# A change to a kernel

A Trainium2 kernel in raw Bass. Each change is traced through the code before it is run; then its result is given, and at the end why.

## The inputs

From the reference program:

~~~python
kernel_name = 'mk_macaron_d1_jaxref_r4_9a4957'
~~~

The reference program's inputs, by name, type and shape:

~~~text
L0_attn_x: float32 [4, 1024, 256]
L0_attn_ln_w: float32 [256]
L0_attn_ln_b: float32 [256]
L0_attn_W_in: float32 [256, 1120]
L0_attn_conv_w: float32 [4, 1, 544]
L0_attn_conv_b: float32 [544]
L0_attn_A_log: float32 [64]
L0_attn_Dp: float32 [64]
L0_attn_dt_bias: float32 [64]
L0_attn_rms_w: float32 [512]
L0_attn_W_out: float32 [512, 256]
L0_ffn_router_w: float32 [8, 256]
L0_ffn_w1: float32 [8, 256, 512]
L0_ffn_w2: float32 [8, 512, 256]
~~~

## The kernel

This version passes the check below. Parts that the changes do not touch are left out, as marked.

~~~python
import math
from contextlib import ExitStack
import concourse.bass as bass
from concourse import mybir
F32, F16, U8 = mybir.dt.float32, mybir.dt.float16, mybir.dt.uint8
U32, I32 = mybir.dt.uint32, mybir.dt.int32
ALU = mybir.AluOpType
ACT = mybir.ActivationFunctionType
AX = mybir.AxisListType
ds = bass.ds
P = 128
B, T, D = 4, 1024, 256
E, HID = 8, 512
QT = P // B
NT = B * T // P
KD, KH = D // P, HID // P
HT = NT // 2
CAP = HT * P + P
# ... lines 19 to 21 left out
WN = E * KD * HID
# ... lines 23 to 25 left out
DI, DS_, DC, NH = 512, 16, 4, 64
# ... lines 27 to 29 left out
GT_, NG = 4, 8
HG = NG // 2
PACK, THREE = 8, 3
XIN, YB, HB = 8, 3, 3
ROW = 2 * D + 6
SPARE = TILES - 2 * HT
NTAKE = 4
# ... lines 37 to 66 left out
def build(nc, a, out):
    with ExitStack() as ctx:
        def sb(name, shape, dt=F32):
            return ctx.enter_context(nc.sbuf_tensor(name, shape, dt))
        def sem(name):
            return ctx.enter_context(nc.semaphore(name))
        banks = [ctx.enter_context(nc.psum_tensor(f"bank{i}", [P, 512], F32)) for i in range(6)]
# ... lines 74 to 77 left out
        halves = [weights[:, i * 2 * WN:(i + 1) * 2 * WN].bitcast(F16) for i in range(4)]
# ... lines 79 to 86 left out
        ident16, before16, ones16, upto16, past16, chunk16 = (cst16[:, i * P:(i + 1) * P] for i in range(6))
        mv = sb("mv", [P, 2 * NT])
        var = sb("var", [P, NT])
        rstd = sb("rstd", [P, NT])
# ... lines 91 to 93 left out
        ychosen = nc.dram_tensor("ychosen", (2 * NT * P + 2 * P * 2 * TILES, D), F32, kind="Internal").ap()
        arena = sb("arena", [P, ARENA])
        lake = sb("lake", [P, LAKE])
        used = [0]
        def carve(cols, dt=F32, rows=P, of=arena):
            n = cols * (1 if dt != F16 else 0) or cols // 2
            at, used[0] = used[0], used[0] + n
            assert used[0] <= (ARENA if of is arena else LAKE), used[0]
            v = of[0:rows, at:at + n]
            return v if dt == F32 else v.bitcast(dt)
        past = carve(NS * E, of=lake)
        used[0] = 0
        xh = [carve(2 * D, of=lake) for p in range(4)]
        drow32 = [carve(GT_ * ROW // 2, of=lake) for p in range(2)]
        xT = [carve(2 * 2 * D, F16, of=lake) for p in range(2)]
        drow32 += [carve(GT_ * ROW // 2, of=lake) for p in range(2)]
        drow = [t.bitcast(F16) for t in drow32]
        rwf = sb("rwf", [P, KD * 2 * E], F16)
# ... lines 112 to 116 left out
        ohb = [sb(f"ohb{p}", [P, GT_ * E], F16) for p in range(2)]
# ... lines 118 to 126 left out
        place = [sb(f"place{p}", [P, 3 * NTAKE]) for p in range(2)]
        wts = sb("wts", [P, 2 * NT])
        zrow = sb("zrow", [P, ROW], F16)
# ... lines 130 to 140 left out
        used[0] = 0
        xTh = [carve(4 * P, F16) for p in range(XIN)]
        tails = carve(XIN * 3)
        xtail = [tails[:, p * 3:(p + 1) * 3].bitcast(F16) for p in range(XIN)]
        hr = [carve(HID) for p in range(2)]
        hq = [carve(HID) for p in range(2)]
        hh = [carve(HID, F16) for p in range(HB)]
        hl = [carve(HID, F16) for p in range(HB)]
        ysb = [carve(D) for p in range(YB)]
        experts_end = used[0]
        used[0] = 0
        stage = [carve(1024) for p in range(NSTAGE)]
        used[0] = 0
        yl = [carve(2 * D, of=lake) for p in range(NYL)]
        yg = [sb(f"yg{p}", [P, 2 * D]) for p in range(2)]
        st = sb("st", [P, 6 * GT_])
        used[0] = 0
        R = carve(NH * QT)
# ... lines 159 to 164 stand in the diff
        used[0] = 0
        U = [carve((NB + 1) * B * (QT + DC - 1), of=lake) for p in range(2)]
        cv = [carve((NB + 1) * P, of=lake) for p in range(2)]
        th = carve((NB + 1) * P, of=lake)
        dtx = [carve(DI, of=lake) for p in range(2)]
        dtxw = carve(DI, of=lake)
        yi = [carve(DI, of=lake) for p in range(2)]
        y1 = carve(DI, of=lake)
        yc = carve(DI, of=lake)
        tz = carve(DI, of=lake)
        gz = [carve(DI, of=lake) for p in range(2)]
        G = carve(DI, of=lake)
        wz = sb("wz", [P, KD * DI])
        wx = sb("wx", [P, KD * DI])
        wbc = sb("wbc", [P, KD * P])
        wdt = sb("wdt", [P, KD * NH])
        wo = sb("wo", [P, NB * D])
        vec = sb("vec", [P, V_OFF[-1]])
        negA = sb("negA", [P, NH])
        xn = sb("xn", [P, D])
        xnT = [sb(f"xnT{p}", [P, D]) for p in range(2)]
# ... lines 186 to 201 left out
        a16 = [sb(f"a16{p}", [P, 2 * NH], F16) for p in range(2)]
# ... lines 203 to 208 left out
        def S(name):
            if name not in s:
                s[name] = sem(name)
            return s[name]
        def hold(eng, name):
            eng.sem_inc(S(f"held_{name}"), 1)
        def until(routing, label):
            for at in routing:
                if at == label:
                    return
        def Xk(k):
            return X[:, ds(k * D, D)] if not isinstance(k, int) else X[:, k * D:(k + 1) * D]
        def tail(t):
            return t[:, 2 * D:ROW].bitcast(F32)
        def row(t, k, n):
            return t[:, ds(k * n, n)]
        xv = a["x"].rearrange("b (k t) d -> k b t d", t=QT)
        ov = out.rearrange("b (k t) d -> k b t d", t=QT)
        NCHUNK = E
        def sync_load(sp):
# ... lines 229 to 231 left out
            def groups_of_x(first, n):
                for g in range(first, first + n):
                    for b in range(B):
                        sp.dma_start(X[b * QT:(b + 1) * QT, g * GT_ * D:(g + 1) * GT_ * D].rearrange("t (k d) -> t k d", d=D),
# ... lines 236 to 239 left out
            groups_of_x(0, HG)
            n = 0
            for v in views:
                for c in range(NCHUNK):
                    if n == NSTAGE:
                        groups_of_x(HG, HG)
# ... lines 246 to 250 left out
        def weight_part(k):
            n, j = k // 2, k % 2
            w, at = (w1, w2)[n // NCHUNK], (n % NCHUNK) * 1024 + j * 512
            return n, w["h"][:, at:at + 512], w["l"][:, at:at + 512], stage[n % NSTAGE][:, j * 512:(j + 1) * 512]
        def split_high(act, k):
            n, hi, lo, raw = weight_part(k)
            act.wait_ge(S(f"stage_in{n % NSTAGE}"), 16 * (n // NSTAGE + 1))
            act.activation(hi, raw, ACT.Copy, scale=WSCALE).then_inc(S("high_done"), 1)
        def split_low(dve, k):
            n, hi, lo, raw = weight_part(k)
            dve.wait_ge(S("high_done"), k + 1)
            m = dve.scalar_tensor_tensor(out=lo, in0=raw, scalar=WSCALE, in1=hi, op0=ALU.mult, op1=ALU.subtract)
# ... lines 263 to 268 stand in the diff
                dve.wait_ge(S("const_in"), 48)
                dve.wait_ge(S("rw_high"), 1)
# ... lines 271 to 275 left out
            def stats(g):
# ... lines 277 to 280 left out
                for j in range(GT_):
                    m = dve.bn_stats(st[:, j * 6:(j + 1) * 6], Xk(g * GT_ + j))
                chain.link(m)
                for j in range(GT_):
                    m = dve.bn_aggr(row(mv, g * GT_ + j, 2), st[:, j * 6:(j + 1) * 6])
                chain.link(m)
                v = mv[:, :].rearrange("p (k two) -> p k two", two=2)[:, g * GT_:(g + 1) * GT_, 1]
                dve.tensor_scalar(row(var, g, GT_), v, EPS, None, ALU.add).then_inc(S("var"), 1)
            def norm(g):
                dve.wait_ge(S("rstd"), g0 + g + 1)
                for h in range(2):
# ... lines 292 to 306 stand in the diff
            pr4 = prod[:, :].rearrange("p (j two e) -> p j two e", two=2, e=E)
            def choose(g):
                dve.wait_ge(S("logit_ps"), 2 * g0 + pair(g, 1) + 1)
                chain.link(dve.tensor_reduce(lg[:, :].rearrange("p (j e) -> p j e", e=E),
                                          logit_ps.rearrange("p (j two e) -> p j e two", two=2, e=E), AX.X, ALU.add))
                for j in range(GT_):
                    m = dve.max(out=row(mx, j, E), in_=row(lg, j, E))
# ... lines 314 to 316 left out
                for j in range(GT_):
                    chain.link(dve.max_index(row(ix, j, E), row(mx, j, E), row(lg, j, E)))
# ... lines 319 to 322 left out
                                          ixf[:, :].unsqueeze(2).to_broadcast([P, 2 * GT_, E]), ALU.is_equal))
                chain.link(dve.tensor_tensor(ohb[g % 2][:, :].rearrange("p (j e) -> p j e", e=E), oh4[:, :, 0], oh4[:, :, 1],
# ... lines 325 to 331 stand in the diff
                                          counted[p][:, :].unsqueeze(1).to_broadcast([P, GT_, E]), ALU.add))
                dve.tensor_tensor(counted[1 - p][:, :], counted[p][:, :], ranks[:, GT_ * E:(GT_ + 1) * E], ALU.add)\
                    .then_inc(S("counted"), 1)
                for x in range(2):
                    m = dve.tensor_tensor(pr4[:, :, x], oh4[:, :, x], rk4, ALU.mult)
                chain.link(m)
# ... lines 338 to 344 stand in the diff
                p = g % 2
                dve.wait_ge(S("ed"), g0 + g + 1)
# ... lines 347 to 350 left out
            def table(p):
                q = 2 * r + p
                dve.wait_ge(S("counted"), (q + 1) * (HG + 1))
# ... lines 354 to 381 left out
                yield ("table", p, 2)
            start_count()
# ... lines 384 to 408 stand in the diff
                yield ("place", g)
                if r == 0 and g < HG:
                    for k in range(g * 4, g * 4 + 4):
                        split_low(dve, k)
                if g % HG == HG - 1:
                    yield from table(g // HG)
                if g == HG - 1:
# ... lines 416 to 418 left out
                    for late in range(HG + 2, NG):
                        stats(late)
                    yield ("split",)
                if g == HG - 1:
# ... lines 423 to 428 stand in the diff
                act.wait_ge(S("const_in"), 48)
                by_half = rwf[:, :].rearrange("p (c two e) -> p c two e", two=2, e=E)
                act.activation(by_half[:, :, 0], rw[:, :].rearrange("p (c e) -> p c e", e=E), ACT.Copy, scale=WSCALE)\
                    .then_inc(S("rw_high"), 1)
            def turned_rows(g):
# ... lines 434 to 464 stand in the diff
                        split_high(act, k)
                if g + 1 < NG:
                    turned_rows(g + 1)
                if r == 0 and g < HG:
                    for k in range(g * 4 + 2, g * 4 + 4):
                        split_high(act, k)
                yield ("turned", g + 1)
                if r == 0 and g == HG - 1:
# ... lines 473 to 475 left out
        def route_pe(pe, r):
            g0 = r * NG
# ... lines 478 to 514 stand in the diff
                    pe.matmul(to[:, j * E:(j + 1) * E], before16, row(o, j, E), start=j == 0, stop=True)
# ... lines 516 to 530 stand in the diff
                    yield ("logits", g + 1)
        def route_pool(pool, r):
            g0 = r * NG
# ... lines 534 to 536 left out
            def power_of(g):
                pool.wait_ge(S("var"), g0 + g + 1)
                hold(pool, "pool")
                pool.tensor_tensor(row(rstd, g, GT_), row(var, g, GT_), row(mhalf, g, GT_), ALU.pow).then_inc(S("rstd"), 1)
# ... lines 541 to 546 left out
            yield ("power", 1)
            if r == 0:
# ... lines 549 to 552 left out
                pool.tensor_copy(tail(zrow)[:, 0:2], const(C_TOK)[:, 2 * NT:]).then_inc(S("zrow_set"), 1)
                pool.wait_ge(S("zrow_set"), 2)
                spare(0)
            for g in range(NG):
                if g + 2 < HG + 2:
                    power_of(g + 2)
                    yield ("power", g + 2)
                if g == HG:
                    for late in range(HG + 2, NG):
# ... lines 562 to 564 left out
                    yield ("power", NG - 1)
                pool.wait_ge(S("slot"), g0 + g + 1)
                pool.wait_ge(S("lo"), 2 * g0 + pair(g, 1) + 1)
                pool.wait_ge(S("tok"), g0 + g + 1)
                hold(pool, "pool")
# ... lines 570 to 576 stand in the diff
            eng.wait_ge(S("pad"), q + 1)
            for e in experts:
                at = eng.value_load(padi[q % 2][0:1, e:e + 1], min_val=0, max_val=(E - 1) * CAP + HT * P)
                eng.dma_start(disp[q % 2][ds(at, P), :], zrow[:, :]).then_inc(S("padded"), 16)
# ... lines 581 to 601 left out
        def experts_sync(sp, r, turns=()):
            words = {}
            for s in range(2 * TILES):
# ... lines 605 to 610 left out
                at = first_row(sp, words, q, t)
                if t == 0:
                    sp.wait_ge(S("padded"), 16 * E * (q + 1))
                    sp.wait_ge(S(f"spare{p}"), 16 * SPARE)
                    for j in range(HG):
                        sp.wait_ge(S(f"scat_{j}"), 16 * 2 * GT_ * (q + 1))
# ... lines 617 to 623 left out
                sp.dma_start(xTh[i].rearrange("p (c t) -> p c t", t=P), disp[p][ds(at, P), 0:2 * D], transpose=True)\
                    .then_inc(S(f"xin_{i}"), 16)
                if not pool_tail(q, t):
                    sp.dma_start(xtail[i], disp[p][ds(at, P), 2 * D:ROW]).then_inc(S(f"xin_{i}"), 16)
                if s in SP_TURNS and r == 0:
                    until(turns, SP_TURNS[s])
# ... lines 630 to 633 left out
        POOL_AT = {5 + i * 29 // 31: ("sent", HG + i // (2 * GT_), i % (2 * GT_)) for i in range(2 * GT_ * HG)}
        POOL_TURNS = {50: ("choice", 0, 0), 52: ("choice", 0, 1), 54: ("choice", 1, 0), 57: ("deviation", 0), 58: ("choice", 1, 1),
                      62: ("choice", 2, 0), 68: ("deviation", 1), 71: ("choice", 2, 1)}
        def experts_store(pool, r, routing, turns=()):
            until(routing, ("power", NG - 1))
            words = {}
            for s in range(2 * TILES):
                q, t, n = 2 * r + s // TILES, s % TILES, 2 * r * TILES + s
                if t + XIN < TILES and pool_tail(q, t + XIN):
                    if t == 0:
                        pool.wait_ge(S("table"), q + 1)
                        pool.wait_ge(S("padded"), 16 * E * (q + 1))
                        for j in range(HG):
                            pool.wait_ge(S(f"scat_{j}"), 16 * 2 * GT_ * (q + 1))
                    at = first_row(pool, words, q, t + XIN)
# ... lines 649 to 664 left out
        def experts_pe(pe, r, routing, turns=()):
# ... lines 666 to 734 left out
        def experts_act(act, r, routing, turns=()):
# ... lines 736 to 752 left out
            def yout(s):
# ... lines 754 to 757 left out
                act.activation(ysb[n % YB][:, :], down_ps(n), ACT.Copy).then_inc(S("ysb"), 1)
# ... lines 759 to 777 left out
        def experts_dve(dve, r, routing, chain, turns=()):
            def take(q, t0):
# ... lines 780 to 792 left out
                other, at, pad = pl[:, 0:w], pl[:, NTAKE:NTAKE + w], pl[:, 2 * NTAKE:2 * NTAKE + w]
# ... lines 794 to 797 left out
                dve.tensor_tensor(didx[:, t0 % NIDX:t0 % NIDX + w], at, pad, ALU.add).then_inc(S("didx"), 1)
            def low(n):
# ... lines 800 to 882 left out
        def mamba_dve(dve, routing, chain):
# ... lines 884 to 906 left out
            def stats(k):
# ... lines 908 to 913 left out
            def norm(k):
                dve.wait_ge(S("m_ra"), k + 1)
                after(dve, "m_xm", k)
                dve.tensor_scalar(xn[:, :], Xk(k), ma[:, 6:7], ma[:, 11:12], ALU.subtract, ALU.mult).then_inc(S("m_xn"), 1)
                dve.tensor_scalar(ma[:, 12:13], ma[:, 10:11], 1.0, None, ALU.add).then_inc(S("m_shift"), 1)
                dve.scalar_tensor_tensor(out=ma[:, 13:14], in0=ma[:, 6:7], scalar=-1.0, in1=ma[:, 10:11],
                                         op0=ALU.mult, op1=ALU.mult).then_inc(S("m_shift"), 1)
# ... lines 921 to 961 left out
            def pairs(k):
                dve.wait_ge(S("m_cbp"), k + 1)
                dve.tensor_tensor(cb[k % 2][:, :], cb_ps, const(C_QM), ALU.mult).then_inc(S("m_cb"), 1)
            def stepped(k):
                p = k % 2
                dve.wait_ge(S("m_xsp"), k + 1)
                dve.tensor_tensor(by_head(dtx[p][:, :]), by_head(banks[4][:, :]), heads(dt_[p][:, :], HP), ALU.mult)\
                    .then_inc(S("m_dtx"), 1)
            def gate_in(k):
                dve.wait_ge(S("m_tz"), k + 1)
                dve.scalar_tensor_tensor(out=gz[k % 2][:, :], in0=tz[:, :], scalar=1.0, in1=banks[3][:, :],
                                         op0=ALU.add, op1=ALU.mult).then_inc(S("m_gz"), 1)
            def carried(k):
                after(dve, "m_car", 16 * k)
                dve.wait_ge(S("m_inter"), k + 1)
                dve.wait_ge(S("m_ee"), k + 1)
                dve.tensor_tensor(by_head(yc[:, :]), by_head(across), heads(ee[:, 0:NH], HP), ALU.mult)\
                    .then_inc(S("m_yi"), 1)
            def weighted(k):
                dve.wait_ge(S("m_ee"), k + 1)
# ... lines 982 to 984 left out
            def faded(k):
                dve.wait_ge(S("m_inter"), k + 1)
                dve.wait_ge(S("m_ee"), k + 1)
# ... lines 988 to 991 left out
            def decays(k, g):
                dve.wait_ge(S("m_L"), 4 * k + g + 1)
                dve.wait_ge(S("m_cb"), k + 1)
# ... lines 995 to 997 left out
            def gate(k):
                p = k % 2
                dve.wait_ge(S("m_sum"), 16 * (k + 1))
                dve.wait_ge(S("m_gz"), k + 1)
                dve.tensor_tensor(G[:, :], yi[p][:, :], gz[p][:, :], ALU.mult).then_inc(S("m_G"), 1)
            for i in range(FIRST, LAST):
# ... lines 1004 to 1007 left out
                if inside(i + 2):
                    stats(i + 2)
                    yield ("stats", i + 2)
# ... lines 1011 to 1016 left out
                if inside(i + 2):
                    norm(i + 2)
                    yield ("norm", i + 2)
                if inside(i):
                    decays(i, 2)
# ... lines 1022 to 1029 stand in the diff
                    silu(i + 1)
                    masked(i + 1)
                    own_batch(i + 1)
                    yield ("masked", i + 1)
                if inside(i + 2):
                    steps(i + 2)
                    yield ("steps", i + 2)
# ... lines 1037 to 1044 stand in the diff
            def deviation(k):
                pool.wait_ge(S("m_va"), k + 1)
                hold(pool, "pool")
# ... lines 1048 to 1057 left out
            def add_out(k):
                pool.wait_ge(S("m_x"), k + 1)
                pool.wait_ge(S("m_xm"), k + 1)
                pool.dma_start(Xk(k), xo[k % 2][:, :], accum_op=ALU.add).then_inc(S("m_xout"), 16)
# ... lines 1062 to 1074 left out
            def add_choice(k, j):
                pool.wait_ge(S("m_yg"), 2 * k + j + 1)
                after(pool, "m_xsum", 16 * (2 * k + j))
                pool.dma_start(Xk(k), yg[k % 2][:, j * D:(j + 1) * D], accum_op=ALU.add).then_inc(S("m_xsum"), 16)
            for i in range(FIRST, LAST):
# ... lines 1080 to 1091 left out
                if inside(i + 3):
                    add_choice(i + 3, 1)
                    yield ("choice", i + 3, 1)
# ... lines 1095 to 1106 stand in the diff
            def load(k):
                after(sp, "m_xsum", 32 * (k - 1))
                sp.dma_start(yg[k % 2][:, :], chosen(k)).then_inc(S(f"yg_{k % 2}"), 16)
            def spread(k):
# ... lines 1111 to 1113 left out
                after(sp, "m_intra", k)
# ... lines 1115 to 1125 left out
            yield from mamba_load(sp)
# ... lines 1127 to 1140 left out
        def mamba_act(act, routing):
# ... lines 1142 to 1145 left out
            for j in range(HG):
                act.wait_ge(S(f"scat_{j}"), 16 * 2 * GT_ * 2)
            yield ("setup",)
            def choices(k):
                p = k % 2
                act.wait_ge(S(f"yg_{p}"), 16 * (k // 2 + 1))
                for j in range(2):
                    act.activation(yg[p][:, j * D:(j + 1) * D], yg[p][:, j * D:(j + 1) * D], ACT.Identity,
                                   scale=row(wts, 2 * k + j, 1)).then_inc(S("m_yg"), 1)
            def sums(k):
                act.wait_ge(S("m_ep"), k + 1)
                after(act, "m_Hd", k)
                act.activation(ee[:, :], sums_ps, ACT.Exp, scale=1.0 / ASCALE).then_inc(S("m_ee"), 1)
            def decays(k, g):
                act.wait_ge(S("m_Lp"), 4 * k + g + 1)
                if g == 0:
                    after(act, "m_intra", k)
                act.activation(by_heads(g), banks[5 - g % 2][:, :].rearrange("p (t h) -> p h t", h=NH), ACT.Exp, scale=1.0 / ASCALE)\
# ... lines 1164 to 1167 left out
            def turned_gate(k):
                act.wait_ge(S("m_GTp"), k + 1)
                after(act, "m_o", k)
                act.activation(GT[:, :], banks[1][:, :], ACT.Copy).then_inc(S("m_GT"), 1)
            def gate_in(k):
# ... lines 1173 to 1175 left out
                act.activation(tz[:, :], banks[3][:, :], ACT.Tanh, scale=0.5).then_inc(S("m_tz"), 1)
            def shifted(k):
                act.wait_ge(S("m_shift"), 2 * (k + 1))
                act.activation(Xk(k), Xk(k), ACT.Identity, scale=ma[:, 12:13], bias=ma[:, 13:14]).then_inc(S("m_xm"), 1)
# ... lines 1180 to 1186 left out
            def out_of_heads(k):
                after(act, "m_yw", 64 * k)
                act.wait_ge(S("m_intra"), k + 1)
                act.activation(y1[:, :].rearrange("t (b r e) -> t r b e", b=B, e=HP),
                               banks[6][:, :].rearrange("t (r b e) -> t r b e", b=B, e=HP), ACT.Copy).then_inc(S("m_y1"), 1)
# ... lines 1192 to 1197 left out
            def steps(k):
# ... lines 1199 to 1201 left out
                act.activation(v_[:, :], v_ps, ACT.Copy).then_inc(S("m_v"), 1)
# ... lines 1203 to 1215 left out
            def channels_bc(k):
# ... lines 1217 to 1219 left out
                act.activation(cv[p][:, NB * P:], banks[2][:, 0:P], ACT.Identity, scale=vc(V_CW, NB * DC + DC - 1, 1),
                               bias=vc(V_CB, NB, 1))
                act.activation(taps(p, DC - 1, QT)[:, NB], banks[2][:, 0:P].rearrange("p (b t) -> p b t", t=QT),
                               ACT.Copy).then_inc(S("m_Ub"), 1)
            def channels(k):
# ... lines 1225 to 1228 left out
                for j in range(NB):
                    act.activation(cv[p][:, j * P:(j + 1) * P], banks[1][:, j * P:(j + 1) * P], ACT.Identity,
                                   scale=vc(V_CW, j * DC + DC - 1, 1), bias=vc(V_CB, j, 1))
                act.activation(taps(p, DC - 1, QT)[:, 0:NB], banks[1][:, :].rearrange("p (j b t) -> p j b t", b=B, t=QT),
                               ACT.Copy).then_inc(S("m_U"), 1)
            def spread_c(k):
# ... lines 1235 to 1237 left out
                act.activation(cm[k % 2][n:2 * n, :], cm[k % 2][0:n, :], ACT.Copy).then_inc(S("m_cm"), 1)
            def finish(k):
# ... lines 1240 to 1242 left out
                act.activation(xo[k % 2][:, :], banks[5][:, 0:D], ACT.Identity, scale=mss[:, 2:3]).then_inc(S("m_x"), 1)
            def skipped(k):
                act.wait_ge(S("m_xdp"), k + 1)
                after(act, "m_G", k - 1)
                act.activation(yi[k % 2][:, :], banks[3][:, :], ACT.Copy).then_inc(S("m_yd"), 1)
            def state(k):
                act.wait_ge(S("m_sp"), k + 1)
                after(act, "m_state", 16 * k)
                act.activation(hn[:, :], banks[7][:, 0:DI // 2], ACT.Copy).then_inc(S("m_hn"), 1)
            def turned_b(k):
                act.wait_ge(S("m_cbp"), k + 1)
                act.wait_ge(S("m_cb"), k + 1)
                act.activation(bt[k % 2][:, :], bt_ps, ACT.Copy).then_inc(S("m_bt"), 1)
            for i in range(FIRST, LAST):
# ... lines 1257 to 1275 left out
                if inside(i + 2):
                    shifted(i + 2)
                    yield ("shifted", i + 2)
                    normed(i + 2)
                    last_taps(i + 2)
# ... lines 1281 to 1286 stand in the diff
                    tanh_conv(i + 1)
                    yield ("tanh", i + 1)
                if inside(i + 2):
# ... lines 1290 to 1296 left out
                if inside(i + 2):
                    channels(i + 2)
# ... lines 1299 to 1306 stand in the diff
            pe.wait_ge(S("m_wo"), 2 * NB)
            def proj(o, w, n, lo, xp, tokens_first, last=True):
                for c in range(KD):
                    x = xnT[xp][:, c * P:(c + 1) * P]
                    ww = w[:, c * n + lo:c * n + lo + (n if tokens_first else P)]
                    m = pe.matmul(o, x if tokens_first else ww, ww if tokens_first else x, start=c == 0,
                                  stop=last and c == KD - 1)
                return m
            def sums(k):
                p = k % 2
                pe.wait_ge(S("m_a"), 2 * (k + 1))
                after(pe, "m_ee", k)
                pe.wait_ge(S("m_v"), k + 1)
                pe.wait_ge(S("m_xnT"), k + 1)
                for r in range(2):
                    rows = slice(r * B * DS_, (r + 1) * B * DS_)
                    for n in range(2):
                        part = a16[p][:, n * NH + r * NH // 2:n * NH + (r + 1) * NH // 2]
                        pe.matmul(sums_ps[rows, 2 * NH:], chunk16[:, rows], part, start=n == 0, stop=n == 1)
# ... lines 1326 to 1329 left out
            def inter(k):
# ... lines 1331 to 1333 left out
                for r in range(2):
                    rows = slice(r * B * DS_, (r + 1) * B * DS_)
                    m = pe.matmul(across[:, r * DI // 2:(r + 1) * DI // 2], cm[k % 2][rows, :], Hs[rows, :], start=True, stop=True)
                m.then_inc(S("m_inter"), 1)
            def decays(k, g):
# ... lines 1339 to 1341 left out
                elif g == 1:
# ... lines 1343 to 1345 left out
                for t in range(g * TG, (g + 1) * TG):
                    o = banks[5 - g % 2][:, (t - g * TG) * NH:(t - g * TG + 1) * NH]
# ... lines 1348 to 1350 left out
            def state(k):
                pe.wait_ge(S("m_yi"), k + 1)
                pe.wait_ge(S("m_dtxw"), k + 1)
                pe.wait_ge(S("m_bt"), k + 1)
                for r in range(2):
                    m = pe.matmul(banks[7][r * B * DS_:(r + 1) * B * DS_, 0:DI // 2], bt[k % 2][:, :],
                                  dtxw[:, r * DI // 2:(r + 1) * DI // 2], start=True, stop=True)
                m.then_inc(S("m_sp"), 1)
            def gate_in(k):
                pe.wait_ge(S("m_yd"), k + 1)
                proj(banks[3][:, :], wz, DI, 0, k % 2, True).then_inc(S("m_z"), 1)
            def turned_gate(k):
# ... lines 1363 to 1365 left out
                for j in range(NB):
                    m = pe.transpose(banks[1][:, j * P:(j + 1) * P], G[:, j * P:(j + 1) * P], ident)
# ... lines 1368 to 1389 left out
            def project_bc(k):
                pe.wait_ge(S("m_xnT"), k + 1)
                after(pe, "m_Ub", k)
                after(pe, "m_cb", k - 1)
                after(pe, "m_bt", k - 1)
                proj(banks[2][:, 0:P], wbc, P, 0, k % 2, False).then_inc(S("m_bcp"), 1)
            def project_in(k):
# ... lines 1397 to 1399 left out
                for j in range(NB):
                    m = proj(banks[1][:, j * P:(j + 1) * P], wx, DI, j * P, k % 2, False)
                m.then_inc(S("m_up"), 1)
            def intra(k):
# ... lines 1404 to 1409 left out
                for r in range(NH // 4):
                    for j in range(4):
                        h = j * (NH // 4) + r
                        m = pe.matmul(banks[6][j * QT:(j + 1) * QT, r * B * HP:(r + 1) * B * HP], by_t[:, h], by_b[:, h],
                                      start=True, stop=True)
                m.then_inc(S("m_intra"), 1)
            def turned_channels(k):
# ... lines 1417 to 1420 left out
                for j in range(NB):
                    m = pe.transpose(banks[4][:, j * P:(j + 1) * P], th[:, j * P:(j + 1) * P], ident)
                m.then_inc(S("m_xsp"), 1)
            def pairs(k):
                n = B * DS_
                pe.wait_ge(S("m_g"), 2 * (k + 1))
                after(pe, "m_cb", k)
                after(pe, "m_bt", k)
# ... lines 1429 to 1433 left out
            def skipped(k):
                after(pe, "m_gz", k)
                for j in range(NB):
                    m = pe.matmul(banks[3][:, j * P:(j + 1) * P], th[:, j * P:(j + 1) * P], diagD[:, j * P:(j + 1) * P],
# ... lines 1438 to 1440 left out
            for i in range(FIRST, LAST):
# ... lines 1442 to 1454 left out
                if inside(i - 1):
                    project_out(i - 1)
# ... lines 1457 to 1462 stand in the diff
                    project_steps(i + 2)
                    project_bc(i + 2)
                    project_in(i + 2)
                    yield ("projected", i + 2)
                if inside(i + 1):
                    turned_channels(i + 1)
# ... lines 1469 to 1475 stand in the diff
            sync_load(sp)
            turns = mamba_sync(sp)
            experts_sync(sp, 0, turns)
            until(turns, None)
# ... lines 1480 to 1482 left out
        def _(act):
            routing = route_act(act, 0)
            later = route_act(act, 1)
            turns = mamba_act(act, later)
            experts_act(act, 0, routing, turns)
            until(turns, None)
# ... lines 1489 to 1491 left out
        def _(pool):
            routing = route_pool(pool, 0)
            later = route_pool(pool, 1)
            turns = mamba_pool(pool, later)
            experts_store(pool, 0, routing, turns)
            until(turns, None)
            experts_store(pool, 1, later)
        @block.vector
        def _(dve):
            chain = Chain(dve, S("chain"))
            routing = route_dve(dve, 0, chain)
            later = route_dve(dve, 1, chain)
            turns = mamba_dve(dve, later, chain)
            experts_dve(dve, 0, routing, chain, turns)
            until(turns, None)
# ... lines 1507 to 1509 left out
        def _(pe):
            routing = route_pe(pe, 0)
            later = route_pe(pe, 1)
            turns = mamba_pe(pe, later)
            experts_pe(pe, 0, routing, turns)
            until(turns, None)
            experts_pe(pe, 1, later)
def constants():
# ... lines 1518 to 1521 left out
    parts = {
# ... lines 1523 to 1529 left out
        C_TOK: np.stack([2 * (p + P * np.arange(NT + 1)[None, :]), (p >= 0) & (np.arange(NT + 1)[None, :] == NT)],
# ... lines 1531 to 1540 left out
def kernel(**inputs):
# ... lines 1542 to 1550 left out
    rows = [np.broadcast_to(g[n], (P, NH)) for n in ("attn_dt_bias", "attn_A_log")]
# ... lines 1552 to 1569 left out
~~~

## The check

Each version is built for the chip and then run in the instruction-level simulator with its race detector on. The run must end, and the outputs must be finite and agree with the reference within bounds. A version can fail by a data race, a semaphore race, a deadlock, NaN or inf, wrong values, a read of memory that it has not written, or a refusal by the build. The simulator fills memory that was never written with NaN and refuses most reads of bytes that still belong to an earlier tile. The race detector takes semaphore waits and drains, with what follows from them, as order. Queue order serves between TensorE's matmuls and transposes, except in the row-tile case below; on another engine it does not order a compute instruction's write after an earlier compute instruction's read, whatever the distance. It also counts as data races, when nothing orders them, two engines on one PSUM bank and 32-partition quadrant, reads included; two matmuls from different row tiles of one tiling mode into one bank and quadrant; and two Pool instructions in which different Q7 cores both read or both write the same 16 partitions, the cores being counted from each operand's start partition. A wait on an engine's compute instruction covers its earlier compute instructions. Most reads of SBUF or PSUM bytes last written under another tensor's name are refused, padding included.

## Change 1, to the kernel above

~~~diff
--- before.py
+++ after.py
@@ -159,6 +159,10 @@
         bd = carve(NH * B * HP)
         GT = carve(DI)
         xo = [carve(D), sb("xo", [P, D])]
+        first_rows32 = carve(GT_ * ROW // 2)
+        first_rows = first_rows32.bitcast(F16)
+        first_xT = carve(2 * 2 * D, F16)
+        assert used[0] <= experts_end
         used[0] = experts_end
         diagD = carve(DI)
         upto = carve(QT * P, F16)
@@ -263,6 +267,20 @@
             m.then_inc(S("stage_used"), 1)
         def pair(g, h):
             return 2 * g + h
+        def early(r, g):
+            return r == 1 and g < 2
+        def rows32_of(r, g):
+            return first_rows32 if r == 1 and g == 0 else drow32[g % HG]
+        def rows_of(r, g):
+            return first_rows if r == 1 and g == 0 else drow[g % HG]
+        def xh_of(r, g, h):
+            return yg[h][:, :] if r == 1 and g == 0 else xh[pair(g, h) % 4]
+        def xT_of(r, g, h):
+            return first_xT if early(r, g) else xT[h]
+        def turned_ps(r, g, h):
+            return banks[0 if early(r, g) else h][:, :]
+        def ranks_of(r, g):
+            return early_rank_ps if r == 1 and g == 0 else rank_ps
         def route_dve(dve, r, chain):
             g0 = r * NG
             if r == 0:
@@ -292,15 +310,15 @@
                     q = 2 * g0 + pair(g, h)
                     for x in range(2):
                         k = g * GT_ + 2 * h + x
-                        m = dve.tensor_scalar(xh[q % 4][:, x * D:(x + 1) * D], Xk(k), row(mv, k, 2)[:, 0:1], row(rstd, k, 1),
+                        m = dve.tensor_scalar(xh_of(r, g, h)[:, x * D:(x + 1) * D], Xk(k), row(mv, k, 2)[:, 0:1], row(rstd, k, 1),
                                               ALU.subtract, ALU.mult)
                     m.then_inc(S("xh"), 1)
             def low(g):
-                d = drow[g % HG].rearrange("p (j c) -> p j c", c=ROW)
+                d = rows_of(r, g).rearrange("p (j c) -> p j c", c=ROW)
                 for h in range(2):
                     q = 2 * g0 + pair(g, h)
                     dve.wait_ge(S("hi"), q + 1)
-                    dve.tensor_tensor(d[:, 2 * h:2 * h + 2, D:2 * D], xh[q % 4].rearrange("p (j c) -> p j c", c=D),
+                    dve.tensor_tensor(d[:, 2 * h:2 * h + 2, D:2 * D], xh_of(r, g, h).rearrange("p (j c) -> p j c", c=D),
                                       d[:, 2 * h:2 * h + 2, 0:D], ALU.subtract).then_inc(S("lo"), 1)
             oh4 = oh[:, :].rearrange("p (j two e) -> p j two e", two=2, e=E)
             rk4 = rk[:, :].rearrange("p (j e) -> p j e", e=E)
@@ -325,7 +343,7 @@
                                           ALU.add))
                 dve.sem_inc(S("ohb"), 1)
             def place_rows(g):
-                p, ranks = g % 2, rank_ps
+                p, ranks = g % 2, ranks_of(r, g)
                 dve.wait_ge(S("rank_ps"), g0 + g + 1)
                 dve.wait_ge(S("counted"), (2 * r + g // HG) * (HG + 1) + g % HG + 1)
                 chain.link(dve.tensor_tensor(rk4, ranks[:, 0:GT_ * E].rearrange("p (j e) -> p j e", e=E),
@@ -338,7 +356,7 @@
                 chain.link(dve.tensor_reduce(slotf[:, :], prod[:, :].rearrange("p (c e) -> p c e", e=E), AX.X, ALU.add))
                 if g0 + g >= HG:
                     dve.wait_ge(S(f"scat_{g % HG}"), 16 * 2 * GT_ * ((g0 + g) // HG))
-                first = drow32[g % HG].rearrange("p (j c) -> p j c", c=ROW // 2)[:, :, D + 2]
+                first = rows32_of(r, g).rearrange("p (j c) -> p j c", c=ROW // 2)[:, :, D + 2]
                 chain.link(dve.tensor_copy(first, ixf[:, :].rearrange("p (j two) -> p j two", two=2)[:, :, 0]))
                 dve.tensor_copy(sloti[g % HG][:, :], slotf[:, :]).then_inc(S("slot"), 1)
             def weights_of(g):
@@ -384,25 +402,32 @@
             stats(0)
             stats(1)
             yield ("stats", 1)
-            if r:
-                dve.wait_ge(S("m_intra"), NT)
             norm(0)
+            yield ("norm", 0)
             low(0)
+            yield ("low", 0)
             for g in range(NG):
                 if g + 2 < HG + 2:
                     stats(g + 2)
                     yield ("stats", g + 2)
-                if g + 1 < NG:
+                if g + 1 < NG and not early(r, g):
                     norm(g + 1)
                     yield ("norm", g + 1)
                 choose(g)
                 yield ("choose", g)
-                if g == 0:
+                if g == 0 and r:
+                    norm(g + 1)
+                    yield ("norm", g + 1)
+                if g == 0 or early(r, g):
                     place_rows(g)
+                    yield ("placed", g)
+                if g == 1 and r:
+                    norm(g + 1)
+                    yield ("norm", g + 1)
                 if g + 1 < NG:
                     low(g + 1)
                     yield ("low", g + 1)
-                if g:
+                if g and not early(r, g):
                     place_rows(g)
                 if g:
                     weights_of(g - 1)
@@ -423,6 +448,7 @@
                     start_count()
             weights_of(NG - 1)
         logit_ps, rank_ps = banks[2][:, 0:GT_ * 2 * E], banks[3][:, 0:(GT_ + 1) * E]
+        early_rank_ps = banks[2][:, GT_ * 2 * E:GT_ * 2 * E + (GT_ + 1) * E]
         def route_act(act, r):
             g0 = r * NG
             if r == 0:
@@ -434,31 +460,41 @@
                 for h in range(2):
                     q = 2 * g0 + pair(g, h)
                     act.wait_ge(S("xt_ps"), q + 1)
-                    if q >= 2:
+                    if early(r, g):
+                        act.wait_ge(S("logit_ps"), q)
+                    elif q >= 2:
                         act.wait_ge(S("logit_ps"), q - 1)
-                    act.activation(xT[h][:, :], banks[h][:, :].bitcast(F16), ACT.Copy).then_inc(S("xt"), 1)
+                    act.activation(xT_of(r, g, h)[:, :], turned_ps(r, g, h).bitcast(F16), ACT.Copy).then_inc(S("xt"), 1)
             def rows(g):
-                d = drow[g % HG].rearrange("p (j c) -> p j c", c=ROW)
+                if r and g == 1:
+                    act.wait_ge(S("m_intra"), NT)
+                d = rows_of(r, g).rearrange("p (j c) -> p j c", c=ROW)
                 if g0 + g >= HG:
                     act.wait_ge(S(f"scat_{g % HG}"), 16 * 2 * GT_ * ((g0 + g) // HG))
                 for h in range(2):
                     q = 2 * g0 + pair(g, h)
                     act.wait_ge(S("xh"), q + 1)
-                    act.activation(d[:, 2 * h:2 * h + 2, 0:D], xh[q % 4].rearrange("p (j c) -> p j c", c=D), ACT.Copy)\
+                    act.activation(d[:, 2 * h:2 * h + 2, 0:D], xh_of(r, g, h).rearrange("p (j c) -> p j c", c=D), ACT.Copy)\
                         .then_inc(S("hi"), 1)
                 tk = const(C_TOK).rearrange("p (k two) -> p k two", two=2)[:, g * GT_:(g + 1) * GT_]
-                act.activation(drow32[g % HG].rearrange("p (j c) -> p j c", c=ROW // 2)[:, :, D:D + 2], tk, ACT.Copy)\
+                act.activation(rows32_of(r, g).rearrange("p (j c) -> p j c", c=ROW // 2)[:, :, D:D + 2], tk, ACT.Copy)\
                     .then_inc(S("tok"), 1)
             def ratio(g):
                 act.wait_ge(S("dm"), g0 + g + 1)
                 act.activation(ed[g % 2][:, :], dm[g % 2][:, :], ACT.Exp, scale=1.0 / WSCALE).then_inc(S("ed"), 1)
             rows(0)
+            yield ("rows", 0)
             turned_rows(0)
+            yield ("turned", 0)
             for g in range(NG):
+                if g == 0 and r:
+                    ratio(g)
+                    yield ("ratio", g)
                 if g + 1 < NG:
                     rows(g + 1)
                     yield ("rows", g + 1)
-                ratio(g)
+                if g or r == 0:
+                    ratio(g)
                 yield ("ratio", g)
                 if r == 0 and g < HG:
                     for k in range(g * 4, g * 4 + 2):
@@ -478,37 +514,41 @@
             if r == 0:
                 pe.wait_ge(S("const_in"), 48)
                 pe.wait_ge(S("rw_low"), 1)
-            def turned_rows(g):
-                for h in range(2):
+            def turned_rows(g, halves=range(2)):
+                for h in halves:
                     q = 2 * g0 + pair(g, h)
                     pe.wait_ge(S("lo"), q + 1)
-                    if q >= 2:
+                    if early(r, g):
+                        pe.wait_ge(S("xt"), q)
+                    elif q >= 2:
                         pe.wait_ge(S("xt"), q - 1)
-                    to = banks[h][:, :].bitcast(F16)
+                    to = turned_ps(r, g, h).bitcast(F16)
                     for x in range(2):
                         for c in range(2 * KD):
                             at = (2 * h + x) * ROW + c * P
                             m = pe.transpose(to[:, (x * 2 * KD + c) * P:(x * 2 * KD + c + 1) * P],
-                                             drow[g % HG][:, at:at + P], ident16)
+                                             rows_of(r, g)[:, at:at + P], ident16)
                     m.then_inc(S("xt_ps"), 1)
-            def logits(g):
-                for h in range(2):
+            def logits(g, halves=range(2)):
+                for h in halves:
                     q = 2 * g0 + pair(g, h)
                     pe.wait_ge(S("xt"), q + 1)
                     if g0 + g:
                         pe.wait_ge(S("ohb"), g0 + g)
+                    if r and g == 1:
+                        pe.wait_ge(S("slot"), g0 + g)
                     for x in range(2):
                         j = 2 * h + x
                         for c in range(2 * KD):
                             m = pe.matmul(logit_ps[:, j * 2 * E:(j + 1) * 2 * E],
-                                          xT[h][:, (x * 2 * KD + c) * P:(x * 2 * KD + c + 1) * P],
+                                          xT_of(r, g, h)[:, (x * 2 * KD + c) * P:(x * 2 * KD + c + 1) * P],
                                           rwf[:, c % KD * 2 * E:(c % KD + 1) * 2 * E], start=c == 0, stop=c == 2 * KD - 1)
                     m.then_inc(S("logit_ps"), 1)
             def ranks(g):
                 pe.wait_ge(S("ohb"), g0 + g + 1)
                 if g0 + g:
                     pe.wait_ge(S("slot"), g0 + g)
-                o, to = ohb[g % 2], rank_ps
+                o, to = ohb[g % 2], ranks_of(r, g)
                 for j in range(GT_):
                     for i in range(j):
                         pe.matmul(to[:, j * E:(j + 1) * E], ones16, row(o, i, E), start=i == 0, stop=False)
@@ -516,15 +556,31 @@
                 for j in range(GT_):
                     m = pe.matmul(to[:, GT_ * E:(GT_ + 1) * E], ones16, row(o, j, E), start=j == 0, stop=j == GT_ - 1)
                 m.then_inc(S("rank_ps"), 1)
-            turned_rows(0)
-            logits(0)
+            def half_by_half(g):
+                for h in range(2):
+                    turned_rows(g, [h])
+                    yield ("turned half", g, h)
+                    logits(g, [h])
+                    yield ("logits half", g, h)
+            if r:
+                pe.wait_ge(S("m_ee"), NT)
+                pe.wait_ge(S("m_bt"), NT)
+                pe.wait_ge(S("m_cb"), NT)
+                yield from half_by_half(0)
+            else:
+                turned_rows(0)
+                logits(0)
             for g in range(NG):
+                if g == 1 and r:
+                    pe.wait_ge(S("m_gz"), NT)
                 ranks(g)
                 yield ("ranks", g)
-                if g == 0 and r:
+                if g == 1 and r:
                     pe.wait_ge(S("m_GT"), NT)
                     pe.wait_ge(S("m_x"), NT)
-                if g + 1 < NG:
+                if early(r, g + 1):
+                    yield from half_by_half(g + 1)
+                elif g + 1 < NG:
                     turned_rows(g + 1)
                     yield ("turned", g + 1)
                     logits(g + 1)
@@ -570,7 +626,7 @@
                 for i in range(2 * GT_):
                     j = i // 2
                     pool.indirect_dma_start(disp[g // HG], bass.IndirectOffsetOnAxis(ap=sloti[g % HG][:, i:i + 1], axis=0),
-                                            drow[g % HG][:, j * ROW:(j + 1) * ROW], None).then_inc(S(f"scat_{g % HG}"), 16)
+                                            rows_of(r, g)[:, j * ROW:(j + 1) * ROW], None).then_inc(S(f"scat_{g % HG}"), 16)
                     yield ("sent", g, i)
         def pads(eng, q, experts):
             eng.wait_ge(S("zrow_set"), 2)
@@ -1022,8 +1078,10 @@
                     decays(i, 3)
                 if inside(i + 1):
                     yield from conv(i + 1)
+                if i == NT - 2:
+                    until(routing, ("stats", 1))
                 if i == NT - 1:
-                    until(routing, ("stats", 1))
+                    until(routing, ("norm", 1))
                 if inside(i):
                     gate_in(i)
                 if inside(i + 1):
@@ -1037,8 +1095,10 @@
                 if inside(i + 1):
                     pairs(i + 1)
                     stepped(i + 1)
+                if i == NT - 2:
+                    until(routing, ("low", 0))
                 if i == NT - 1:
-                    until(routing, ("place", 0))
+                    until(routing, ("placed", 1))
         def mamba_pool(pool, routing):
             pool.wait_ge(S("m_in"), 16 * 6)
             pool.memset(taps(1, QT, DC - 1), 0.0).then_inc(S("m_zeroed"), 1)
@@ -1095,12 +1155,12 @@
                 if i == OVER:
                     all_stored(pool, 1)
                     pool.memset(bd[:, :], 0.0).then_inc(S("m_zeroed"), 1)
+                if i == NT - 2:
+                    until(routing, ("power", 1))
                 if i == NT - 1:
-                    until(routing, ("power", 1))
+                    until(routing, ("sent", 0, 2 * GT_ - 1))
                 if inside(i):
                     add_turned(i)
-                if i == NT:
-                    until(routing, ("sent", 0, 2 * GT_ - 1))
                 if inside(i - 1):
                     add_out(i - 1)
         def mamba_sync(sp):
@@ -1281,6 +1341,8 @@
                     yield ("normed", i + 2)
                 if inside(i - 1):
                     finish(i - 1)
+                if i == NT - 1:
+                    until(routing, ("turned", 0))
                 if inside(i):
                     out_of_heads(i)
                 if inside(i + 1):
@@ -1299,8 +1361,10 @@
                     yield ("channels", i + 2)
                 if inside(i + 1):
                     turned_b(i + 1)
+                if i == NT - 2:
+                    until(routing, ("rows", 0))
                 if i == NT - 1:
-                    until(routing, ("ratio", 0))
+                    until(routing, ("turned", 1))
         def mamba_pe(pe, routing):
             pe.wait_ge(S("m_in"), 16 * 6)
             pe.wait_ge(S("m_one"), 6)
@@ -1457,6 +1521,8 @@
                 if inside(i + 2):
                     turned_norm(i + 2)
                     yield ("turned_norm", i + 2)
+                if i == NT - 1:
+                    until(routing, ("logits half", 0, 1))
                 if inside(i):
                     intra(i)
                 if inside(i + 2):
@@ -1469,7 +1535,7 @@
                     pairs(i + 1)
                     skipped(i + 1)
                 if i == NT - 1:
-                    until(routing, ("ranks", 0))
+                    until(routing, ("ranks", 1))
         block = ctx.enter_context(nc.Block())
         @block.sync
         def _(sp):
~~~

### Trace

1. The hunks in order.
 - `first_rows32` and `first_xT` are carved in the arena, with an assert.
 - Helpers redirect round 1: group 0 takes `yg` as xh and `first_rows`; groups 0 and 1 take `first_xT` and bank 0; group 0 ranks go to bank 2.
 - `norm`, `low` and `place_rows` use the helpers. The DVE wait `m_intra` NT leaves; `norm`/`place_rows` are reordered for early groups.
 - `early_rank_ps` is bank 2, columns 64..103.
 - ACT: early `logit_ps` wait, `m_intra` wait in `rows(1)`, `ratio(0)` before `rows(1)`.
 - PE: half-by-half transposes and logits, waits on `m_ee`, `m_bt`, `m_cb`, `m_gz`, `slot`; `m_GT`/`m_x` move to g == 1.
 - Pool scatters `rows_of`. The mamba loops get new `until` points at i = 30 and 31.

2. Arena space. Experts: xTh 8*256 = 2048, tails 24, hr 1024, hq 1024, hh 768, hl 768, ysb 768, so `experts_end` = 6424. Mamba: R 2048, bd 64*4*8 = 2048 (HP = 512/64 = 8), GT 512, xo 256, giving 4864. `first_rows32` is 4*518/2 = 1036, ending at 5900; `first_xT` is 512, ending at 6412. The assert holds with 12 columns left.

3. Are the arena bytes free? `first_rows` (4864..5900) lies on the end of hh[2], hl and ysb[0]; `first_xT` on ysb. The round 0 store DMAs of ysb are covered by Pool's `all_stored(pool, 1)` before the memset of `bd`, whose `m_zeroed` precedes the PE's use of bd, and ACT follows mamba results through many waits. In round 1, hl and ysb are rewritten only from tiles whose load follows `sp.wait_ge(S(f"scat_{j}"), 16 * 2 * GT_ * (q + 1))`, at q = 2 that is 384, so the group 0 scatter has read `first_rows`. The PE read `first_xT` before its expert matmuls. All 518 F16 columns per row are written: 0..255 by ACT, 256..511 by `low`, words 256, 257 by tok and 258 by `place_rows`.

4. `yg` as xh. Shape [P, 2D] F32 equals xh. The last mamba users are `choices(31)` and `add_choice(31, 1)` at Pool i = 28. DVE `norm(0)` runs at the end of i = 30, after mamba `stats(31)` at i = 29, which needs X after those adds. Its wait (lines 908 to 913) is left out; the dataflow needs the sum, so nothing printed contradicts the order.

5. Lake overlaps of group 1. Mamba: U 0..1400, cv 1400..2680, th 2680..3320, dtx 3320..4344, dtxw to 4856, yi to 5880, y1 to 6392. xh[2], xh[3] are 1024..2048: U[1], cv[0] and the head of cv[1]. Can `norm(1)` hit DVE's own earlier reads, which queue order does not protect? `conv(31)` and `silu(31)` are at i = 30, before `low(0)`; `choose(0)` then waits `logit_ps`, which follows PE on `lo` from `low(0)`, and links its chain. So those reads are covered, and ACT's tanh read precedes the `silu` result.

6. drow[1] is 3084..4120: th tail, dtx[0], most of dtx[1]. ACT `rows(1)` waits `m_intra` 32, which is PE `intra(31)`, after the PE reads of th in `turned_channels(31)` and `skipped(31)`, and after the DMA that feeds bd. DVE `weighted(31)` reads dtx; its call is in the left-out loop head before `decays(i, 2)`, since every later call is printed, hence before `norm(1)`. ACT waits `xh` from `norm(1)`. The dropped DVE wait is thus replaced. DVE `low(1)` follows `hi`, and `place_rows(1)` follows `low(1)`.

7. Group 2 goes back to normal buffers. Its drow[2] (5144..6180) covers yi[1] and y1, xT[0] covers yi[0]. DVE's last `until` is ("placed", 1), and `norm(2)` comes after that yield, so it runs after `gate(31)`, which waited `m_sum` 512. ACT `rows(2)` waits its `xh`. This closes both.

8. Bank 0 and `first_xT`, q = 16..19. For q = 17 PE waits `xt` ≥ 17, so copy 16 has left bank 0; ACT waits `logit_ps` ≥ 17, so half 16 has read `first_xT`. PE runs logits 16 before transpose 17, so ACT's wait can be met. For q = 20, PE waits only `xt` ≥ 19, but bank 0 was last used by q = 19. PE's `logits(1, [1])` already waited `xt` ≥ 20. That closes it.

9. Mamba's use of bank 0 and 2. Before ("logits half", 0, 1) at i = 31 PE has passed `sums(31)`, `inter(31)`, `state(31)` (all calls lie in the loop head, left out; `state` waits `m_yi` 32), and then `m_ee`, `m_bt`, `m_cb` at 32. Whatever of sums, cb, bt or across sits there has been read. Which bank holds `sums_ps` or `across` is not printed, but each reader is covered. The later mamba work at i = 31 and 32 prints banks 6, 1 and 5, not 0 or 2.

10. Bank 2 shared by logits and ranks. The Trainium skill on PSUM makes two engines in one bank and quadrant a collision even at other columns. `ranks(0)` waits `ohb` 9, after `choose(0)` read logits. `place_rows(0)` reads columns 64..103 before `slot` 9; `logits(1)` waits `slot` ≥ g0+1 = 9. `ranks(1)` moves to bank 3 after `m_gz` 32 and `slot` 9. A `start` there clears bits, not data, and each group ends before the next begins, so rank sums stay.

11. Deadlock, i = 30. DVE `stats(1)` → Pool power(1), before `add_turned(30)` → DVE `norm(0)` after `stepped(31)` → ACT `rows(0)` after `turned_b(31)` → DVE `low(0)`. `add_turned(30)` depends on none of that reversed; Pool needs only `var`.

12. Deadlock, i = 31. PE half 0 needs `lo`, `xt`; ACT copies before `out_of_heads(31)`, which needs `intra(31)`, issued after the logits. DVE `choose(0)`, `norm(1)`, then `gate_in(31)`; PE then `ranks(0)`; DVE `place_rows(0)`. ACT runs `ratio(0)`, `rows(1)`; DVE `low(1)`; PE half 1; `choose(1)`; `ranks(1)` with `m_gz` 32 from `gate_in(31)`; `place_rows(1)`. Pool waits `slot` 9 before `add_turned(31)`; does any of this chain need `add_turned(31)`? Only `gate(31)` at i = 32 does. Power(2) needs `stats(2)`, issued before `choose(0)`. No cycle appears.

13. Moved PE waits: `m_GT` and `m_x` come after the ("ranks", 1) yield, so they run after mamba's i = 32 on PE, which issues `turned_gate(31)`. Placed there they are satisfiable, and they guard bank 1 before `turned_rows(2)` writes it. The second ("ratio", 0) yield is harmless, for no printed `until` targets it after the first.

14. `add_out(30)` now follows the scatters. Round 1 stats up to group 3 read X tiles 0..15, stored far earlier; the wait in lines 277 to 280 is left out.

15. Weighing: each reused buffer and bank has a wait that covers the last reader, counts agree and no cycle shows. The riskiest new access is ACT's write of drow[1] over th and dtx, closed by `act.wait_ge(S("m_intra"), NT)` with the `xh` wait. Residual risk sits in left-out waits around `yg` and the early bank 0 use. The forecast is a pass.

Verdict before the run: it passes the check (chance of passing: 76 in 100).

### Result

The version passed the check. It also gave the right result on a Trainium2 chip.

## Why change 1 passed

A near version deadlocked:

~~~text
DeadlockException: Deadlock detected!
simulate(): machine quiescent with 33 timeline(s) still parked — deadlock:
  core 0 I-10556: parked on SemWait { wait: SyncWait { sync_type: semaphore, id: 214, ant_name: Some("m_ss"), wait_mode: sem_ge_imm, wait_value: Some(32), wait_reg: None }, receive_overhead_ns: 8 }
  core 0 I-16647: parked on SemWait { wait: SyncWait { sync_type: semaphore, id: 164, ant_name: Some("hi"), wait_mode: sem_ge_imm, wait_value: Some(21), wait_reg: None }, receive_overhead_ns: 7 }
[cut]
~~~

From that version to this one:

~~~diff
--- before.py
+++ after.py
@@ -411,5 +411,5 @@
                     stats(g + 2)
                     yield ("stats", g + 2)
-                if g + 1 < NG and not (g == 0 and r):
+                if g + 1 < NG and not early(r, g):
                     norm(g + 1)
                     yield ("norm", g + 1)
@@ -419,11 +419,14 @@
                     norm(g + 1)
                     yield ("norm", g + 1)
-                if g == 0:
+                if g == 0 or early(r, g):
                     place_rows(g)
                     yield ("placed", g)
+                if g == 1 and r:
+                    norm(g + 1)
+                    yield ("norm", g + 1)
                 if g + 1 < NG:
                     low(g + 1)
                     yield ("low", g + 1)
-                if g:
+                if g and not early(r, g):
                     place_rows(g)
                 if g:
@@ -1096,5 +1099,5 @@
                     until(routing, ("low", 0))
                 if i == NT - 1:
-                    until(routing, ("place", 1))
+                    until(routing, ("placed", 1))
         def mamba_pool(pool, routing):
             pool.wait_ge(S("m_in"), 16 * 6)
~~~

The riskiest spot is where `mamba_dve` pauses at i = 31. `gate(31)` waits for `m_sum` 512, and ACT's `finish(31)`, at i = 32, depends on the gated row. DVE must therefore return from routing without needing ACT work queued behind `finish(31)`.

ACT stops at `until(routing, ("turned", 1))`: `rows(1)` is issued, `rows(2)` is not. So `hi` can reach 20 (2 × 8 + 4), and only `rows(2)` gives 21.

In the near version DVE was to run to `("place", 1)`. On that path `low(2)` stood before `place_rows(1)`, and its `dve.wait_ge(S("hi"), q + 1)` with q = 20 asks for 21. That is the parked `hi` 21, on the only printed line that waits on `hi`. The parked `m_ss` 32 is likely tile 31's tail, starved because DVE never reached `gate(31)`; the line that waits on it is not printed.

This version runs `place_rows(1)` and `yield ("placed", g)` before `low(g + 1)`, and `until(routing, ("placed", 1))` stops there. DVE then needs `hi` 20 at most. The rule comes from the code: each engine's program is one order, so a wait placed before the work that feeds its own signal can never be met.

The trace in hindsight. The forecast was right. Step 12 decided it: the walk ends at `place_rows(1)` and finds no cycle, and step 7 places `norm(2)` after the `("placed", 1)` yield. Neither names `low(2)` and `hi` 21 as the danger.

Step 7 is false in "xT[0] covers yi[0]". `xT[0]` is 4120..4632, over `dtx[1]`'s tail and `dtxw`; `yi[0]` is 4856..5368, under `xT[1]` and the head of `drow[2]`. Step 9's list of the banks that later mamba work prints leaves out bank 3, which DVE's `gate_in(31)` reads at i = 31; its point that banks 0 and 2 are not among them stands. The other recounted numbers hold, among them 6412 against 6424 and 384.

Steps 4, 6, 9 and 14 rested on left-out waits or calls, and step 7 on the left-out call of `gate`. The pass settles those doubts for the simulator; the correct chip run shows one good result.

To carry over. When a change interleaves two phases on several engines by stopping generators at labels, list for each engine which signals it has issued at its stop, and check that no other engine waits before its own stop for a later one.
